# A change to a kernel

A Trainium2 kernel in raw Bass for eight cores. Each change is traced through the code before it is run; then its result is given, and at the end why.

## The inputs

The reference program's inputs, by name, type and shape, before any split over the cores:

~~~text
L0_attn_x: float32 [2, 2048, 256]
L0_attn_wq: float32 [256, 256]
L0_attn_bq: float32 [256]
L0_attn_wu: float32 [256, 256]
L0_attn_bu: float32 [256]
L0_ffn_ln_gamma: float32 [256]
L0_ffn_ln_beta: float32 [256]
L0_ffn_fc1_q: int32 [256, 1024]
L0_ffn_fc1_scales: float32 [2, 1024]
L0_ffn_fc1_bias: float32 [1024]
L0_ffn_fc2_q: int32 [1024, 256]
L0_ffn_fc2_scales: float32 [8, 256]
L0_ffn_fc2_bias: float32 [256]
~~~

## The kernel

This version passes the check below. Parts that the changes do not touch are left out, as marked.

~~~python
from contextlib import ExitStack
import numpy as np
import concourse.bass as bass
import concourse.mybir as mybir
F32 = mybir.dt.float32
F32R = mybir.dt.float32r
I32 = mybir.dt.int32
ALU = mybir.AluOpType
ACT = mybir.ActivationFunctionType
AX = mybir.AxisListType
NCORES = 8
P = 128
EMB = 256
HD = 16
CH = EMB // HD
ROWS = 512
GROUPS = ROWS // P
EH = EMB // P
PLACES = CH // EH
F = 1024
FC = F // P
EPS = 1e-5
SCALE = float(EMB) ** -0.5
# ... lines 24 to 27 left out
QT = 512
QS = P * CH // QT
VW = 32
# ... lines 31 to 44 stand in the diff
        return nc.dram_tensor(name, shape, dt, kind=kind).ap()
    n_columns = 5 * EH + FC + FC * EH + EH * FC
    x_rows = dram("x_rows", [GROUPS, P, EMB])
    x_cols = dram("x_cols", [EH, P, ROWS])
    wq_t = dram("wq_t", [P, EH, EMB])
    wu_t = dram("wu_t", [P, EH, EMB])
    fc1_q = dram("fc1_q", [P, EH * F], I32)
    fc2_q = dram("fc2_q", [P, FC * EMB], I32)
    columns = dram("columns", [P, n_columns])
    bq_row = dram("bq_row", [1, EMB])
    out_cols = dram("out_cols", [EH, P, ROWS], kind="ExternalOutput")
    with ExitStack() as ctx:
        def sb(name, shape, dt=F32):
            return ctx.enter_context(nc.sbuf_tensor(name, shape, dt))
        def sem(name):
            return ctx.enter_context(nc.semaphore(name))
        with ExitStack() as early:
# ... lines 62 to 72 stand in the diff
        queries = sb("queries", [P, GROUPS, PLACES, P], F32R)
        values = sb("values", [P, GROUPS, CH, VW])
        x_in = sb("x_in", [P, GROUPS, EMB])
        xT = sb("xT", [P, EH, ROWS])
        xn = sb("xn", [P, GROUPS, EMB])
        hn = sb("hn", [P, GROUPS, EMB])
        xnT = sb("xnT", [P, EH, ROWS])
        hT = sb("hT", [P, EH, ROWS])
        hT_hi = sb("hT_hi", [P, EH, ROWS], F32R)
        hT_lo = sb("hT_lo", [P, EH, ROWS], F32R)
        wq_sb = sb("wq_sb", [P, EH, EMB])
        wu_sb = sb("wu_sb", [P, EH, EMB])
        w1_hi = sb("w1_hi", [P, EH * F], F32R)
# ... lines 86 to 94 stand in the diff
        y_pre = sb("y_pre", [P, 3, ROWS])
        u = sb("u", [P, EH, ROWS])
        b2_half = sb("b2_half", [P, EH])
        s2_quarter = sb("s2_quarter", [P, EH, FC])
        ident = sb("ident", [P, P])
# ... lines 100 to 104 left out
        ln_half = sb("ln_half", [P, GROUPS])
        ln_rstd = sb("ln_rstd", [P, GROUPS])
# ... lines 107 to 113 stand in the diff
        excess = sb("excess", [P, 3])
        excess_top = sb("excess_top", [P, 1])
        excess_all = sb("excess_all", [1, 1])
        wide = sb("wide", [1, 1], I32)
        rden = sb("rden", [P, QT // VW])
        res = sb("res", [P, 2, EH, P])
        acc_T = sb("acc_T", [P, QT])
# ... lines 121 to 126 left out
        row_max = q_hi[:, 0, 1, 0:CHUNKS].bitcast(F32)
        neg = q_hi[0:CHUNKS, 1, 0, :].bitcast(F32)
        neg_hi = q_lo[0:CHUNKS, 0, 0, :]
        neg_lo = q_lo[0:CHUNKS, 0, 1, :]
        gate = hn[:, :, :].rearrange("p g e -> p (g e)").rearrange("p (h n) -> p h n", h=EH)
# ... lines 132 to 136 left out
            return cols[:, at - n:at]
        bq_c, bu_c, gamma_c, beta_c, b2_c = (column(EH) for _ in range(5))
# ... lines 139 to 147 stand in the diff
        w_loaded = [sem("w1_loaded"), sem("w2_loaded")]
        late_loaded = sem("late_loaded")
# ... lines 150 to 168 left out
        queries0_ready = sem("queries0_ready")
        keys0_ready = sem("keys0_ready")
# ... lines 171 to 173 left out
        stacked = [None] + [sem(f"stacked{g}") for g in range(1, GROUPS)]
        q_sq_ready = sem("q_sq_ready")
        values_ready = sem("values_ready")
        length2_ready = sem("length2_ready")
        own_top_ready = sem("own_top_ready")
        own_diag_ready = sem("own_diag_ready")
        tops_in_psum = sem("tops_in_psum")
        head_top_ready = sem("head_top_ready")
        shift_ready = sem("shift_ready")
        neg_ready = sem("neg_ready")
# ... lines 184 to 190 left out
        side_free = sem("side_free")
# ... lines 192 to 204 left out
        scored = sem("scored")
        exped = sem("exped")
        pv_done = sem("pv_done")
        acc_turned = sem("acc_turned")
# ... lines 209 to 212 left out
        s_saved = sem("s_saved")
# ... lines 214 to 217 left out
        rowmax_scored = sem("rowmax_scored")
        rowmax_reduced = sem("rowmax_reduced")
        row_max_ready = sem("row_max_ready")
        row_max_turned = sem("row_max_turned")
        block = ctx.enter_context(nc.Block())
        PARTS = [slice(0, 1), slice(1, GROUPS)]
        def rows_of(g):
            return slice(g * P, (g + 1) * P)
        def rows_of_part(n):
            return slice(PARTS[n].start * P, PARTS[n].stop * P)
        SIDE = CHECK + 1
        def side_count(again, n):
            return SIDE + n - FC1 + 1 if again else n + 1
        def group_count(again, g):
            return again * GROUPS + g
        def shift_rows(g):
            return (y_hi if g < 2 else y_lo)[0:2, (g % 2) * FC // 2:(g % 2 + 1) * FC // 2, :]\
# ... lines 235 to 246 stand in the diff
            sp.dma_start(wq_sb[:, :, :], wq_t).then_inc(wq_loaded, 16)
            sp.dma_start(bq_sb[:, :], bq_row).then_inc(bq_loaded, 16)
# ... lines 249 to 251 left out
            sp.dma_start(w1_int[:, :], fc1_q).then_inc(w_loaded[0], 16)
            sp.dma_start(w2_int[:, :], fc2_q).then_inc(w_loaded[1], 16)
            sp.dma_start(wu_sb[:, :, :], wu_t).then_inc(late_loaded, 16)
            sp.dma_start(xT[:, :, :], x_cols.rearrange("h p n -> p h n")).then_inc(late_loaded, 16)
            def stack(g, part, key_place, query_place):
                flat = part[:, g - 1, :, :].bitcast(F32)
                for copy in range(COPIES):
                    for place in key_place:
                        start = copy * K_ROWS + place * HD
                        sp.dma_start(keys[start:start + HD, g, :, :].bitcast(F32)
                                     .rearrange("d (c h) n -> d c (h n)", h=EH),
                                     flat.rearrange("p h n -> p (h n)")).then_inc(stacked[g], 16)
                    for place in query_place:
                        start = copy * K_ROWS + place * HD
                        sp.dma_start(queries[start:start + HD, g, :, :].bitcast(F32), flat[:, copy, :])\
                            .then_inc(stacked[g], 16)
# ... lines 268 to 299 left out
        def _(pool):
            pool.memset(ident[:, :], 0.0).then_inc(ident_ready, 1)
# ... lines 302 to 305 left out
            pool.memset(values[:, :, :, HD:VW], 1.0).then_inc(value_ones_ready, 1)
            pool.wait_ge(ones_ready, 1)
            pool.tensor_scalar(ones_r[:, :], ones[0:2, :], 1.0, 0.0, ALU.mult, ALU.add).then_inc(ones_r_ready, 1)
            def square(g):
                pool.wait_ge(values_ready, g + 1)
                pool.tensor_tensor(q_sq[:, g, :].rearrange("p (c d) -> p c d", d=HD), values[:, g, :, 0:HD],
                                   values[:, g, :, 0:HD], ALU.mult).then_inc(q_sq_ready, 1)
            def round_weights(n):
                pool.wait_ge(w_loaded[n], 16)
                pool.tensor_scalar((w1_hi, w2_hi)[n][:, :], (w1_int, w2_int)[n][:, :], -128.0, 1.0,
                                   ALU.add, ALU.mult).then_inc(w_hi_ready, 1)
            pool.wait_ge(q0_hi_ready, 1)
# ... lines 318 to 324 stand in the diff
                pool.wait_ge(q_hi_ready, h + 1)
                pool.tensor_tensor(q_lo[:, :, h, :], q_cols[:, :, h, :], q_hi[:, :, h, :].bitcast(F32), ALU.subtract)\
                    .then_inc(q_lo_ready, 1)
            for h in range(EH):
# ... lines 329 to 334 stand in the diff
                pool.wait_ge(hT_hi_ready, h + 1)
                pool.tensor_tensor(hT_lo[:, h, :], hT[:, h, :], hT_hi[:, h, :].bitcast(F32), ALU.subtract)\
                    .then_inc(hT_lo_ready, 1)
            round_weights(1)
            def feed_forward(again):
                for f in range(FC):
                    n = again * FC + f
                    pool.wait_ge(y_ready, n + 1)
                    pool.tensor_scalar(y_hi[:, f, :], y[f % 2], 1.0, 0.0, ALU.mult, ALU.add).then_inc(y_hi_ready, 1)
# ... lines 344 to 354 left out
            def finish(again):
                for g in range(GROUPS - 1):
                    n = group_count(again, g)
                    pool.wait_ge(s_saved, EH * (n + 1))
                    if again * 2 + g >= 2:
                        pool.wait_ge(stored[g % 2], 16 * (again * 2 + g // 2))
                    pool.tensor_tensor(res[:, g % 2, :, :], s_cols[:, g, :, :], gate[:, :, rows_of(g)], ALU.mult)\
                        .then_inc(gated, 1)
                    pool.wait_ge(gated, again * (GROUPS - 1) + g + 1)
                    pool.tensor_tensor(res[:, g % 2, :, :], res[:, g % 2, :, :], xT[:, :, rows_of(g)], ALU.add)\
                        .then_inc(res_ready, 1)
# ... lines 366 to 371 left out
            with pool.If(is_wide):
                feed_forward(1)
                pool.wait_ge(gate_ready, 2 * GROUPS)
                finish(1)
        @block.scalar
        def _(act):
# ... lines 378 to 384 stand in the diff
                           .to_broadcast([P, CH, 2 * COPIES, HD]), ACT.Copy).then_inc(key_hi_spread, 1)
            act.wait_ge(q0_lo_ready, 1)
            act.activation(query_rows[:, :, 1, :, :], q0_lo[:, :, :].bitcast(F32).unsqueeze(2)
# ... lines 388 to 394 stand in the diff
                act.wait_ge(side_free, side_count(again, FC1 + EH * f + EH - 1))
                if n >= 2:
                    act.wait_ge(y_ready, n - 1)
                act.activation(y_tanh[f % 2], y_pre[:, f % 3, :], ACT.Tanh, scale=0.5).then_inc(y_tanh_ready, 1)
# ... lines 399 to 420 stand in the diff
            with act.If(is_wide):
                for f in range(FC):
# ... lines 423 to 430 stand in the diff
                count = 0
                def link(ins):
# ... lines 433 to 472 left out
            def save_values(g, source):
                return dve.tensor_copy(values[:, g, :, 0:HD].rearrange("p (c h) d -> p h c d", h=EH),
                                       source.rearrange("p (h d c) -> p h c d", h=EH, d=HD))
# ... lines 476 to 479 left out
            def own_tops(first, last):
                dve.wait_ge(length2_ready, last)
                dve.tensor_reduce(own_top[:, first:last], length2[:, first:last, :], AX.X, ALU.max).then_inc(own_top_ready, 1)
                dve.wait_ge(own_top_ready, min(first, 1) + 1)
                for g in range(first, last):
                    dve.tensor_scalar(own_diag[:, max(g - 1, 0), :], ident[:, :], own_top[:, g:g + 1], None, ALU.mult)\
                        .then_inc(own_diag_ready, 1)
            def head_shifts(first, last, source):
                dve.tensor_reduce(head_top[:, first:last], source.rearrange("p (g n) -> p g n", n=P), AX.X, ALU.max)\
                    .then_inc(head_top_ready, 1)
                dve.wait_ge(head_top_ready, min(first, 1) + 1)
                dve.tensor_scalar(shift[:, first:last], head_top[:, first:last], -SCALE, None, ALU.mult)\
                    .then_inc(shift_ready, 1)
# ... lines 493 to 508 stand in the diff
            lengths(0)
            dve.wait_ge(ident_ready, 2)
# ... lines 511 to 517 stand in the diff
            head_shifts(0, 1, top0_ps)
            for i in range(1, 4):
                save_keys0(i)
            for _ in rest:
                pass
            dve.wait_ge(cols_loaded, 16)
            dve.tensor_scalar(b2_half[:, :], b2_c, 0.5, None, ALU.mult).then_inc(halves_ready, 1)
            dve.tensor_scalar(s2_quarter[:, :, :].rearrange("p h f -> p (h f)"), s2_c, 0.25, None, ALU.mult)\
# ... lines 526 to 531 left out
            def turn_h(h):
                n = TURN_H + h
                dve.wait_ge(side_in_psum, n + 1)
                dve.tensor_scalar(hT[:, h, :], bank_of(0, n), gamma_c[:, h:h + 1], beta_c[:, h:h + 1],
                                  ALU.mult, ALU.add).then_inc(side_free, 1)
# ... lines 537 to 549 left out
            def hidden(again, f):
# ... lines 551 to 554 left out
                dve.scalar_tensor_tensor(out=y[f % 2], in0=y_tanh[f % 2], scalar=1.0, in1=y_pre[:, f % 3, :],
                                         op0=ALU.add, op1=ALU.mult).then_inc(y_ready, 1)
            def seed_u(again):
# ... lines 558 to 560 left out
                for h in range(EH):
                    dve.tensor_scalar(u[:, h, :], xnT[:, h, :], b2_half[:, h:h + 1], None, ALU.add).then_inc(u_seeded, 1)
            def add_z(again, h, f):
# ... lines 564 to 567 left out
                else:
                    dve.wait_ge(side_free, side_count(again, n - 1))
                dve.scalar_tensor_tensor(out=u[:, h, :], in0=bank_of(again, n), scalar=s2_quarter[:, h, f:f + 1],
                                         in1=u[:, h, :], op0=ALU.mult, op1=ALU.add).then_inc(side_free, 1)
            def clamp_u(again, h):
                dve.wait_ge(side_free, side_count(again, FC2 + FC * (h + 1) - 1))
                dve.tensor_scalar(gate_den[:, h, :], u[:, h, :], LARGEST_EXP, -LARGEST_EXP, ALU.min, ALU.max)\
                    .then_inc(clamped_ready, 1)
# ... lines 576 to 582 stand in the diff
                    dve.wait_ge(attn_ready, EH * n)
                blocks = QT // VW // EH
                for k in range(EH):
                    columns_of_half = slice(k * QT // EH, (k + 1) * QT // EH)
                    dve.transpose(acc_T[:, columns_of_half], acc_ps[g % 2][:, columns_of_half]).then_inc(acc_turned, 1)
                tokens = acc_T.rearrange("p (t d) -> p t d", d=VW)
                for k in range(EH):
                    mine = slice(k * blocks, (k + 1) * blocks)
                    dve.wait_ge(acc_turned, EH * n + k + 1)
                    dve.reciprocal(rden[:, mine], tokens[:, mine, HD]).then_inc(rden_ready, 1)
                if n:
                    dve.wait_ge(attn_T_ready, EH * n)
                for k in range(EH):
                    mine = slice(k * blocks, (k + 1) * blocks)
                    dve.wait_ge(rden_ready, EH * n + k + 1)
                    dve.tensor_tensor(attn[:, k, :].rearrange("p (s m d) -> p s m d", m=2, d=HD),
                                      tokens[:, mine, 0:HD].rearrange("p (m s) d -> p s m d", m=2),
                                      rden[:, mine].rearrange("p (m s) -> p s m", m=2).unsqueeze(3)
                                      .to_broadcast([P, blocks // 2, 2, HD]), ALU.mult).then_inc(attn_ready, 1)
                if n:
                    dve.wait_ge(s_in_psum, EH * n)
# ... lines 604 to 609 stand in the diff
                else:
# ... lines 611 to 613 left out
                for h in range(EH):
                    dve.wait_ge(s_in_psum, EH * n + h + 1)
                    s_part, bias = s_place(g, h), bu_c[:, h:h + 1]
                    if g < GROUPS - 1:
                        dve.tensor_scalar(s_cols[:, g, h, :], s_part, bias, None, ALU.add).then_inc(s_saved, 1)
                    else:
                        dve.scalar_tensor_tensor(out=s_cols[:, g, h, :], in0=s_part, scalar=bias, in1=gate[:, h, rows_of(g)],
                                                 op0=ALU.add, op1=ALU.mult).then_inc(s_saved, 1)
                if g == GROUPS - 1:
                    for h in range(EH):
                        dve.wait_ge(s_saved, EH * n + h + 1)
                        dve.tensor_tensor(res[:, g % 2, h, :], s_cols[:, g, h, :], xT[:, h, rows_of(g)], ALU.add)\
                            .then_inc(last_res_ready, 1)
            def excesses(part):
# ... lines 628 to 633 left out
                dve.tensor_reduce(excess_top[:, :], length2[:, :, :], AX.XY, ALU.max).then_inc(excess_ready, 1)
                dve.wait_ge(excess_ready, 3)
                dve.tensor_scalar(excess[:, 0:2], w_top[:, :], 1.0 / EXACT_INTEGER, None, ALU.mult).then_inc(excess_ready, 1)
                dve.tensor_scalar(excess[:, 2:3], excess_top[:, :], SCALE / BOUND_LIMIT, None, ALU.mult)\
                    .then_inc(excess_ready, 1)
                dve.wait_ge(excess_ready, 5)
                dve.tensor_reduce(excess_top[:, :], excess[:, :], AX.X, ALU.max).then_inc(excess_ready, 1)
# ... lines 641 to 651 stand in the diff
                        h = n - TURN_X
                        dve.wait_ge(side_in_psum, n + 1)
                        dve.tensor_copy(xnT[:, h, rows_of_part(1)], bank_of(0, n)[:, 0:LATER * P]).then_inc(xnT_ready[1], 1)
                        dve.wait_ge(xnT_ready[1], h + 1)
                        dve.sem_inc(side_free, 1)
                    elif n < ROWS_Q:
# ... lines 658 to 662 left out
                        dve.sem_inc(side_free, 1)
                    elif n < TURN_H:
                        groups = (1, 2) if n == ROWS_Q else (3,)
                        dve.wait_ge(side_in_psum, n + 1)
                        for i, q in enumerate(groups):
                            save_values(q, bank_of(0, n)[:, i * EMB:(i + 1) * EMB]).then_inc(values_ready, 1)
                        dve.wait_ge(values_ready, groups[-1] + 1)
                        dve.sem_inc(side_free, 1)
# ... lines 671 to 685 left out
                    else:
# ... lines 687 to 689 left out
                        dve.sem_inc(side_free, 1)
# ... lines 691 to 699 left out
                    if n == FC2 + FC:
                        excesses(2)
                    if n >= FC2 and (n - FC2 + 1) % FC == 0:
                        clamp_u(0, (n - FC2) // FC)
                for g in range(GROUPS):
                    if t == SIDE_SLOTS[FC2 + FC] + 2 + g:
# ... lines 706 to 718 stand in the diff
                seed_u(1)
                for f in range(FC):
# ... lines 721 to 731 left out
                for t in range(CHUNKS):
                    for h in range(2):
                        dve.wait_ge(rowmax_scored, 2 * t + h + 1)
                        dve.tensor_reduce(half_max[:, t, h:h + 1], score_ps[h][:, :], AX.X, ALU.max)\
                            .then_inc(rowmax_reduced, 1)
# ... lines 737 to 749 stand in the diff
                for h in range(EH):
                    mm = pe.transpose(place[:, h * P:(h + 1) * P], q_cols[:, g - 1, h, :], ident[:, :])
                return mm
            def keep_warm(place, times):
                for _ in range(times):
# ... lines 755 to 766 stand in the diff
                mm = pe.matmul(place, ones[:, :], own_diag[:, 0:last - first, :].rearrange("p g n -> p (g n)"),
# ... lines 768 to 788 stand in the diff
            pe.wait_ge(query_hi_spread, 1)
            pe.wait_ge(query_lo_spread, 1)
# ... lines 791 to 805 stand in the diff
                else:
                    w1, w2, parts = [w1_hi] * 2, [w2_hi] * 2, [1, 0]
                if n < PROJECT_Q:
# ... lines 809 to 835 stand in the diff
                        pe.wait_ge(hT_hi_ready, EH)
# ... lines 837 to 843 stand in the diff
                    if n == FC2:
                        pe.wait_ge(w_hi_ready, 2)
# ... lines 846 to 858 stand in the diff
                    mm = pe.matmul(target[:, b * QT:(b + 1) * QT], keys[half, g, c, :],
                                   queries[half, g, 4 * h:4 * h + 4, :].rearrange("p c n -> p (c n)"),
                                   start=True, stop=not shifted)
                if shifted:
# ... lines 863 to 887 stand in the diff
                    if not again:
                        pe.wait_ge(values_ready, g + 1)
                        if g == 0:
                            pe.wait_ge(value_ones_ready, 1)
                        pe.wait_ge(side_free, len([s for s in SIDE_SLOTS if s < t]))
# ... lines 893 to 902 stand in the diff
            def project(again, g):
# ... lines 904 to 909 stand in the diff
                            mm = pe.matmul(s_place(g, h), wu_sb[:, k, h * P:(h + 1) * P], attn_T[:, k, :],
                                           start=(k == 0), stop=(k == EH - 1))
                    mm.then_inc(s_in_psum, EH)
                else:
                    for k in range(EH):
                        pe.wait_ge(attn_T_ready, EH * n + k + 1)
                        for h in range(EH):
                            mm = pe.matmul(s_place(g, h), wu_sb[:, k, h * P:(h + 1) * P], attn_T[:, k, :],
                                           start=(k == 0), stop=(k == EH - 1))
# ... lines 919 to 940 stand in the diff
            with pe.If(is_wide):
                pe.wait_ge(s_saved, EH * GROUPS)
                pe.wait_ge(w_lo_ready, 1)
                for n in range(FC1, FC2):
                    side(1, n)
                pe.wait_ge(w_lo_ready, 2)
                for n in range(FC2, CHECK):
                    side(1, n)
                for t in range(CHUNKS):
# ... lines 950 to 958 stand in the diff
                attention(1)
    return nc
def kernel(L0_attn_x, L0_attn_wq, L0_attn_bq, L0_attn_wu, L0_attn_bu, L0_ffn_ln_gamma, L0_ffn_ln_beta,
# ... lines 962 to 982 left out
    for core in range(NCORES):
# ... lines 984 to 986 left out
    done = run_bass_kernel_spmd(nc, in_maps, core_ids=list(range(NCORES)))
    rows = [done.results[core]["out_cols"].reshape(EMB, ROWS).T for core in range(NCORES)]
    return np.ascontiguousarray(np.concatenate(rows, axis=0).reshape(shape))
~~~

## The check

Each version is built for the chip and then run in the instruction-level simulator with its race detector on. The run must end, and the outputs must be finite and agree with the reference within bounds. A version can fail by a data race, a semaphore race, a deadlock, NaN or inf, wrong values, a read of memory that it has not written, or a refusal by the build. The simulator fills memory that was never written with NaN and refuses most reads of bytes that still belong to an earlier tile. The race detector takes semaphore waits and drains, with what follows from them, as order. Queue order serves between TensorE's matmuls and transposes, except in the row-tile case below; on another engine it does not order a compute instruction's write after an earlier compute instruction's read, whatever the distance. It also counts as data races, when nothing orders them, two engines on one PSUM bank and 32-partition quadrant, reads included; two matmuls from different row tiles of one tiling mode into one bank and quadrant; and two Pool instructions in which different Q7 cores both read or both write the same 16 partitions, the cores being counted from each operand's start partition. A wait on an engine's compute instruction covers its earlier compute instructions. Most reads of SBUF or PSUM bytes last written under another tensor's name are refused, padding included.

## Change 1, to the kernel above

~~~diff
--- before.py
+++ after.py
@@ -31,14 +31,51 @@
 K_ROWS = 4 * HD
 COPIES = P // K_ROWS
 LATER = GROUPS - 1
-WARM = (34, 6, 6, 10, 18)
+WARM = (34, 6, 6, 18)
 HIDDEN_STEPS = 6
-RING = 3
+REST_STEPS = 10
+RING = 9
+SCORE_SLOTS = 3
 CHUNKS = GROUPS * CH
 NEWTON = 3
 TURN_X, PROJECT_Q, ROWS_Q, TURN_H, TOP, FC1, FC2 = 0, 2, 4, 6, 8, 9, 9 + EH * FC
 CHECK = FC2 + EH * FC
-SIDE_SLOTS = [t for t in range(CHUNKS) if t < CH or t % CH >= 5][:CHECK + 1]
+PROJECT_AT = 4
+SIDE_SLOTS = [t for t in range(CHUNKS) if 2 <= t % CH <= CH - 2 and (t < CH or t % CH != PROJECT_AT)][:CHECK + 1]
+def score_units():
+    sizes = ([2, 1] * 10 + [2], [1] + [2, 1] * 10 + [1])
+    units, half = [], 0
+    for g in range(GROUPS):
+        for size in sizes[g % 2]:
+            units.append((half, size))
+            half += size
+    return units
+UNITS = score_units()
+UNIT_OF = {first + i: k for k, (first, size) in enumerate(UNITS) for i in range(size)}
+LAST_UNIT_OF_SLOT_BEFORE = [max([UNIT_OF[n - SCORE_SLOTS] for n in range(first, first + size) if n >= SCORE_SLOTS], default=None)
+                            for first, size in UNITS]
+def passes():
+    batches, batch = [[0]], []
+    for k in range(1, len(UNITS)):
+        batch.append(k)
+        if UNITS[k][1] == 2 or k + 1 == len(UNITS) or (len(batch) == 2 and UNITS[batch[0]][1] == 1):
+            batches.append(batch)
+            batch = []
+    order, t = [], 0
+    for batch in batches:
+        last = t
+        while last < CHUNKS and UNIT_OF[2 * last + 1] <= batch[-1] - 2:
+            last += 1
+        order.append((batch, list(range(t, last))))
+        t = last
+    order.append(([], list(range(t, CHUNKS))))
+    return order
+PASSES = passes()
+SCORED_BEFORE = {t: max(k for batch, _ in PASSES[:i + 1] for k in batch) for i, (_, chunks) in enumerate(PASSES) for t in chunks}
+for first, size in UNITS:
+    assert first % RING + size <= RING and first % SCORE_SLOTS + size <= SCORE_SLOTS
+for n in range(RING, 2 * CHUNKS):
+    assert SCORED_BEFORE[(n - RING) // 2] < UNIT_OF[n]
 def build_program():
     nc = bass.Bass("TRN2", target_bir_lowering=False, num_devices=NCORES)
     def dram(name, shape, dt=F32, kind="ExternalInput"):
@@ -62,11 +99,15 @@
             w1_again = early.enter_context(nc.sbuf_tensor("w1_again", [P, EH * F], I32))
             w2_again = early.enter_context(nc.sbuf_tensor("w2_again", [P, FC * EMB], I32))
             w_lo = early.enter_context(nc.sbuf_tensor("w_lo", [P, FC * EMB], F32R))
+            key_rows = early.enter_context(nc.sbuf_tensor("key_rows", [P, CH, 2 * COPIES, 2, HD], F32R))
+            query_rows = early.enter_context(nc.sbuf_tensor("query_rows", [P, CH, 2, 2, HD], F32R))
             w1_int = early.enter_context(nc.sbuf_tensor("w1_int", [P, EH * F], I32))
             w2_int = early.enter_context(nc.sbuf_tensor("w2_int", [P, FC * EMB], I32))
-            key_rows = early.enter_context(nc.sbuf_tensor("key_rows", [P, CH, 2 * COPIES, 2, HD], F32R))
-            query_rows = early.enter_context(nc.sbuf_tensor("query_rows", [P, CH, 2, 2, HD], F32R))
-        ring = sb("ring", [P, RING, CH * P])
+            q0_hi = early.enter_context(nc.sbuf_tensor("q0_hi", [P, CH, HD], F32R))
+            q0_lo = early.enter_context(nc.sbuf_tensor("q0_lo", [P, CH, HD], F32R))
+            q_cols = early.enter_context(nc.sbuf_tensor("q_cols", [P, LATER, EH, P], F32))
+            own_diag = early.enter_context(nc.sbuf_tensor("own_diag", [P, LATER, P], F32))
+        ring = sb("ring", [P, RING, 2 * QT])
         y_hi = sb("y_hi", [P, FC, ROWS], F32R)
         y_lo = sb("y_lo", [P, FC, ROWS], F32R)
         keys = sb("keys", [P, GROUPS, CH, P], F32R)
@@ -86,9 +127,6 @@
         w2_hi = sb("w2_hi", [P, FC * EMB], F32R)
         cols = sb("cols", [P, n_columns])
         bq_sb = sb("bq_sb", [1, EMB])
-        q0_hi = sb("q0_hi", [P, CH, HD], F32R)
-        q0_lo = sb("q0_lo", [P, CH, HD], F32R)
-        q_cols = sb("q_cols", [P, LATER, EH, P])
         q_hi = sb("q_hi", [P, LATER, EH, P], F32R)
         q_lo = sb("q_lo", [P, LATER, EH, P], F32R)
         q_sq = sb("q_sq", [P, GROUPS, EMB])
@@ -107,7 +145,6 @@
         ln_tmp = sb("ln_tmp", [P, GROUPS])
         length2 = sb("length2", [P, GROUPS, CH])
         own_top = sb("own_top", [P, GROUPS])
-        own_diag = sb("own_diag", [P, LATER, P])
         head_top = sb("head_top", [P, GROUPS])
         shift = sb("shift", [P, GROUPS])
         w_top = sb("w_top", [P, 2])
@@ -139,9 +176,11 @@
         b1_c = column(FC)
         s1_c = column(FC * EH).rearrange("p (f k) -> p f k", k=EH)
         s2_c = column(EH * FC)
-        PA, PB, PC, PD = [ctx.enter_context(nc.psum_tensor(f"pair{i}", [P, 2 * QT], F32)) for i in range(4)]
-        score_ps = [PA, PB, PC]
-        acc_ps = [PD[:, 0:QT], PD[:, QT:2 * QT]]
+        scores_ps = ctx.enter_context(nc.psum_tensor("scores", [P, SCORE_SLOTS * 2 * QT], F32))
+        accs_ps = ctx.enter_context(nc.psum_tensor("accs", [P, 2 * QT], F32))
+        score_ps = [scores_ps[:, i * 2 * QT:(i + 1) * 2 * QT] for i in range(SCORE_SLOTS)]
+        acc_ps = [accs_ps[:, 0:QT], accs_ps[:, QT:2 * QT]]
+        bank = [scores_ps[:, i * QT:(i + 1) * QT] for i in range(2 * SCORE_SLOTS)]
         x_loaded = [sem(f"x_loaded{g}") for g in range(GROUPS)]
         wq_loaded = sem("wq_loaded")
         cols_loaded = sem("cols_loaded")
@@ -235,12 +274,10 @@
                 .rearrange("r f n -> r (f n)").rearrange("r (c b n) -> r b c n", b=COPIES, n=P)
         STACKS = 2 * COPIES * 4
         def s_place(g, h):
-            return acc_ps[g % 2][:, h * P:(h + 1) * P] if g < GROUPS - 1 else PA[:, h * QT:h * QT + P]
-        def query_bank(i):
-            return (PC[:, 0:QT], PD[:, 0:QT])[i]
-        def key_bank(i):
-            return (PC[:, QT:2 * QT], PD[:, QT:2 * QT], PC[:, 0:QT], PC[:, QT:2 * QT])[i]
-        q0_ps, top0_ps = PB[:, 0:EMB], PB[:, QT:QT + P]
+            return acc_ps[g % 2][:, h * P:(h + 1) * P] if g < GROUPS - 1 else bank[h][:, 0:P]
+        query_bank = [bank[4], acc_ps[0]]
+        key_bank = [bank[5], acc_ps[1], acc_ps[0], acc_ps[1]]
+        x0_ps, q0_ps, top0_ps = bank[0][:, 0:EH * P], bank[1][:, 0:EMB], bank[5][:, 0:P]
         @block.sync
         def _(sp):
             sp.dma_start(x_in[:, 0, :], x_rows[0]).then_inc(x_loaded[0], 16)
@@ -318,7 +355,6 @@
             pool.tensor_scalar(query_rows[:, :, 0, :, :], q0_hi[:, :, :].bitcast(F32).unsqueeze(2)
                                .to_broadcast([P, CH, 2, HD]), 1.0, 0.0, ALU.mult, ALU.add).then_inc(query_hi_spread, 1)
             square(0)
-            round_weights(0)
             def split_q(h):
                 pool.wait_ge(q_cols_ready, h + 1)
                 pool.tensor_scalar(q_hi[:, :, h, :], q_cols[:, :, h, :], 1.0, 0.0, ALU.mult, ALU.add).then_inc(q_hi_ready, 1)
@@ -329,6 +365,7 @@
                 split_q(h)
             for g in range(1, GROUPS):
                 square(g)
+            round_weights(0)
             for h in range(EH):
                 pool.wait_ge(side_free, side_count(0, TURN_H + h))
                 pool.tensor_scalar(hT_hi[:, h, :], hT[:, h, :], 1.0, 0.0, ALU.mult, ALU.add).then_inc(hT_hi_ready, 1)
@@ -378,7 +415,7 @@
             act.wait_ge(ones_ready, 1)
             act.activation(warm_exp[:, :], ones[:, 0:1], ACT.Exp)
             act.wait_ge(x0_turned, 1)
-            act.activation(xnT[:, :, rows_of(0)], PA[:, 0:EH * P].rearrange("p (h n) -> p h n", h=EH), ACT.Copy)\
+            act.activation(xnT[:, :, rows_of(0)], x0_ps.rearrange("p (h n) -> p h n", h=EH), ACT.Copy)\
                 .then_inc(xnT_ready[0], 1)
             act.wait_ge(q0_hi_ready, 1)
             act.activation(key_rows[:, :, :, 0, :], q0_hi[:, :, :].bitcast(F32).unsqueeze(2)
@@ -388,7 +425,7 @@
                            .to_broadcast([P, CH, 2, HD]), ACT.Copy).then_inc(query_lo_spread, 1)
             for i in range(2):
                 act.wait_ge(query_bank_turned, i + 1)
-                act.activation(queries[:, 0, i * 4:(i + 1) * 4, :].rearrange("p c n -> p (c n)"), query_bank(i), ACT.Copy)\
+                act.activation(queries[:, 0, i * 4:(i + 1) * 4, :].rearrange("p c n -> p (c n)"), query_bank[i], ACT.Copy)\
                     .then_inc(queries0_ready, 1)
             def tanh(again, f):
                 n = again * FC + f
@@ -399,22 +436,23 @@
             def exp_u(again, h):
                 act.wait_ge(clamped_ready, again * EH + h + 1)
                 act.activation(gate_den[:, h, :], gate_den[:, h, :], ACT.Exp, scale=-1.0).then_inc(exp_u_ready, 1)
-            def exponentials(again, t):
-                g, c = divmod(t, CH)
-                if not again and c == 0:
+            def exponential(again, k):
+                first, size = UNITS[k]
+                g = first // (2 * CH)
+                if not again and first % (2 * CH) == 0:
                     act.wait_ge(shift_ready, min(g, 1) + 1)
-                for h in range(2):
-                    half = 2 * t + h
-                    act.wait_ge(scored, again * 2 * CHUNKS + half + 1)
-                    act.activation(ring[:, t % RING, h * 2 * QT:(h + 1) * 2 * QT], score_ps[half % 3][:, :], ACT.Exp,
-                                   bias=0.0 if again else shift[:, g:g + 1], scale=SCALE).then_inc(exped, 1)
-            for t in range(CHUNKS):
-                exponentials(0, t)
+                act.wait_ge(scored, again * len(UNITS) + k + 1)
+                slot, place = first % SCORE_SLOTS, first % RING
+                act.activation(ring[:, place:place + size, :].rearrange("p s n -> p (s n)"),
+                               scores_ps[:, slot * 2 * QT:(slot + size) * 2 * QT], ACT.Exp,
+                               bias=0.0 if again else shift[:, g:g + 1], scale=SCALE).then_inc(exped, 1)
+            for k in range(len(UNITS)):
+                exponential(0, k)
                 for f in range(FC):
-                    if t == SIDE_SLOTS[FC1 + EH * f + 1] + 1:
+                    if k == SCORED_BEFORE[SIDE_SLOTS[FC1 + EH * f + 1]] + 1:
                         tanh(0, f)
                 for h in range(EH):
-                    if t == SIDE_SLOTS[FC2 + FC * (h + 1) - 1] + 2:
+                    if k == SCORED_BEFORE[SIDE_SLOTS[FC2 + FC * (h + 1) - 1]] + 2:
                         exp_u(0, h)
             act.wait_ge(wide_ready, 1)
             is_wide = act.value_load(wide[0:1, 0:1])
@@ -423,8 +461,8 @@
                     tanh(1, f)
                 for h in range(EH):
                     exp_u(1, h)
-                for t in range(CHUNKS):
-                    exponentials(1, t)
+                for k in range(len(UNITS)):
+                    exponential(1, k)
         @block.vector
         def _(dve):
             def layer_norm(src, dst, groups, step, loaded, done):
@@ -493,16 +531,16 @@
             for _ in layer_norm(x_in, xn, PARTS[0], ln_step[0], x_loaded, xn_ready[0]):
                 pass
             rest = layer_norm(x_in, xn, PARTS[1], ln_step[1], x_loaded, xn_ready[1])
-            for _ in range(2 * LATER):
+            for _ in range(2 * LATER + REST_STEPS):
                 next(rest)
             dve.wait_ge(q0_in_psum, 1)
             by_place = q0_ps.rearrange("p (h d c) -> p c h d", h=EH, d=HD)
             dve.tensor_copy(q0_hi[:, :, :].rearrange("p (c h) d -> p c h d", h=EH), by_place).then_inc(q0_hi_ready, 1)
+            save_values(0, q0_ps).then_inc(values_ready, 1)
             dve.wait_ge(q0_hi_ready, 1)
             dve.tensor_tensor(q0_lo[:, :, :].rearrange("p (c h) d -> p c h d", h=EH), by_place,
                               q0_hi[:, :, :].bitcast(F32).rearrange("p (c h) d -> p c h d", h=EH), ALU.subtract)\
                 .then_inc(q0_lo_ready, 1)
-            save_values(0, q0_ps).then_inc(values_ready, 1)
             dve.wait_ge(q0_lo_ready, 1)
             dve.tensor_copy(key_rows[:, :, :, 1, :], q0_lo[:, :, :].bitcast(F32).unsqueeze(2)
                             .to_broadcast([P, CH, 2 * COPIES, HD])).then_inc(key_lo_spread, 1)
@@ -511,7 +549,7 @@
             own_tops(0, 1)
             def save_keys0(i):
                 dve.wait_ge(key_bank_turned, i + 1)
-                dve.tensor_copy(keys[:, 0, i * 4:(i + 1) * 4, :].rearrange("p c n -> p (c n)"), key_bank(i))\
+                dve.tensor_copy(keys[:, 0, i * 4:(i + 1) * 4, :].rearrange("p c n -> p (c n)"), key_bank[i])\
                     .then_inc(keys0_ready, 1)
             save_keys0(0)
             dve.wait_ge(tops_in_psum, 1)
@@ -576,7 +614,7 @@
             def gate_reciprocal(again, h, g):
                 dve.wait_ge(gate_den_ready, again * EH + h + 1)
                 dve.reciprocal(gate[:, h, rows_of(g)], gate_den[:, h, rows_of(g)]).then_inc(gate_rec_ready, 1)
-            def finish(again, g):
+            def normalise(again, g):
                 n = group_count(again, g)
                 dve.wait_ge(pv_done, n + 1)
                 if n:
@@ -604,6 +642,8 @@
                 for k in range(EH):
                     dve.wait_ge(attn_ready, EH * n + k + 1)
                     dve.transpose(attn_T[:, k, :], attn[:, k, :]).then_inc(attn_T_ready, 1)
+            def save_s(again, g):
+                n = group_count(again, g)
                 if g < GROUPS - 1:
                     if again:
                         dve.wait_ge(gated, (GROUPS - 1) * again)
@@ -641,11 +681,13 @@
             for t in range(CHUNKS):
                 g, c = divmod(t, CH)
                 if g and c == 0:
-                    finish(0, g - 1)
+                    normalise(0, g - 1)
                     if g == 1:
                         seed_u(0)
                     if g < 3:
                         excesses(g - 1)
+                if g and c == PROJECT_AT:
+                    save_s(0, g - 1)
                 if t in SIDE_SLOTS:
                     n = SIDE_SLOTS.index(t)
                     if n < PROJECT_Q:
@@ -706,13 +748,14 @@
                         gate_reciprocal(0, 0, g)
                     if t == SIDE_SLOTS[-1] + 3:
                         gate_reciprocal(0, 1, g)
-            finish(0, GROUPS - 1)
+            normalise(0, GROUPS - 1)
+            save_s(0, GROUPS - 1)
             dve.wait_ge(wide_ready, 1)
             is_wide = dve.value_load(wide[0:1, 0:1])
             with dve.If(is_wide):
                 def rest_of_weights(n):
                     dve.wait_ge(w_loaded[n], 32)
-                    dve.scalar_tensor_tensor(out=w_lo[:, :], in0=(w1_int, w2_int)[n][:, :], scalar=-128.0,
+                    dve.scalar_tensor_tensor(out=w_lo[:, :], in0=(w1_again, w2_again)[n][:, :], scalar=-128.0,
                                              in1=(w1_hi, w2_hi)[n][:, :].bitcast(F32), op0=ALU.add, op1=ALU.subtract)\
                         .then_inc(w_lo_ready, 1)
                 rest_of_weights(0)
@@ -737,13 +780,14 @@
                 dve.wait_ge(rowmax_reduced, 2 * CHUNKS)
                 dve.tensor_reduce(row_max[:, :], half_max[:, :, :], AX.X, ALU.max).then_inc(row_max_ready, 1)
                 dve.wait_ge(row_max_turned, 1)
-                dve.tensor_scalar(neg_hi[:, :], PC[0:CHUNKS, 0:P], -1.0, None, ALU.mult).then_inc(neg_ready, 1)
-                dve.tensor_scalar(neg[:, :], PC[0:CHUNKS, 0:P], -1.0, None, ALU.mult).then_inc(row_max_turned, 1)
+                dve.tensor_scalar(neg_hi[:, :], score_ps[2][0:CHUNKS, 0:P], -1.0, None, ALU.mult).then_inc(neg_ready, 1)
+                dve.tensor_scalar(neg[:, :], score_ps[2][0:CHUNKS, 0:P], -1.0, None, ALU.mult).then_inc(row_max_turned, 1)
                 dve.wait_ge(row_max_turned, 2)
                 dve.wait_ge(neg_ready, 1)
                 dve.tensor_tensor(neg_lo[:, :], neg[:, :], neg_hi[:, :].bitcast(F32), ALU.subtract).then_inc(neg_ready, 1)
                 for g in range(GROUPS):
-                    finish(1, g)
+                    normalise(1, g)
+                    save_s(1, g)
         @block.tensor
         def _(pe):
             def turn_q(g, place):
@@ -755,12 +799,12 @@
                     pe.transpose(place[:, 0:P], ident[:, :], ident[:, :])
             def turn_queries0(i):
                 for c in range(4 * i, 4 * i + 4):
-                    mm = pe.transpose(query_bank(i)[:, (c % 4) * P:(c % 4 + 1) * P], query_rows[:, 2 * c:2 * c + 2, :, :, :]
+                    mm = pe.transpose(query_bank[i][:, (c % 4) * P:(c % 4 + 1) * P], query_rows[:, 2 * c:2 * c + 2, :, :, :]
                                       .bitcast(F32).rearrange("p c l r d -> p (c l r d)"), ident[:, :])
                 mm.then_inc(query_bank_turned, 1)
             def turn_keys0(i):
                 for t in range(4 * i, 4 * i + 4):
-                    mm = pe.transpose(key_bank(i)[:, (t % 4) * P:(t % 4 + 1) * P], key_rows[:, t, :, :, :].bitcast(F32)
+                    mm = pe.transpose(key_bank[i][:, (t % 4) * P:(t % 4 + 1) * P], key_rows[:, t, :, :, :].bitcast(F32)
                                       .rearrange("p r l d -> p (r l d)"), ident[:, :])
                 mm.then_inc(key_bank_turned, 1)
             def head_tops(first, last, place):
@@ -768,21 +812,21 @@
                                start=True, stop=True)
                 return mm
             pe.wait_ge(ident_ready, 2)
-            keep_warm(PD, WARM[0])
+            keep_warm(accs_ps, WARM[0])
             pe.wait_ge(xn_ready[0], 1)
             for h in range(EH):
-                mm = pe.transpose(PA[:, h * P:(h + 1) * P], xn[:, 0, h * P:(h + 1) * P], ident[:, :])
+                mm = pe.transpose(x0_ps[:, h * P:(h + 1) * P], xn[:, 0, h * P:(h + 1) * P], ident[:, :])
             mm.then_inc(x0_turned, 1)
             pe.wait_ge(ones_ready, 1)
             pe.wait_ge(bq_loaded, 16)
             pe.matmul(q0_ps, ones[0:1, :], bq_sb[:, :], start=True, stop=False)
-            keep_warm(PD, WARM[1])
+            keep_warm(accs_ps, WARM[1])
             pe.wait_ge(wq_loaded, 16)
             pe.wait_ge(xnT_ready[0], 1)
             for k in range(EH):
                 mm = pe.matmul(q0_ps, xnT[:, k, rows_of(0)], wq_sb[:, k, :], start=False, stop=(k == EH - 1))
             mm.then_inc(q0_in_psum, 1)
-            keep_warm(PD, WARM[2])
+            keep_warm(accs_ps, WARM[2])
             pe.wait_ge(key_hi_spread, 1)
             pe.wait_ge(key_lo_spread, 1)
             turn_keys0(0)
@@ -791,15 +835,16 @@
             turn_queries0(0)
             turn_queries0(1)
             turn_keys0(1)
-            pe.wait_ge(own_diag_ready, 1)
-            pe.wait_ge(values_ready, 1)
-            head_tops(0, 1, top0_ps).then_inc(tops_in_psum, 1)
-            keep_warm(PA, WARM[3])
             def side(again, n):
-                bank = acc_ps[1 if again else (SIDE_SLOTS[n] // CH + 1) % 2]
+                place = acc_ps[1 if again else (SIDE_SLOTS[n] // CH + 1) % 2]
                 done = side_count(again, n)
                 if n:
                     pe.wait_ge(side_free, done - 1)
+                if not again and SIDE_SLOTS[n] >= CH:
+                    g, c = divmod(SIDE_SLOTS[n], CH)
+                    pe.wait_ge(acc_turned, EH * g)
+                    if c > PROJECT_AT:
+                        pe.wait_ge(s_saved, EH * g)
                 if again:
                     w1, w2 = [w_lo, w_lo, w1_hi, w1_hi], [w_lo, w_lo, w2_hi, w2_hi]
                     parts = [1, 0, 1, 0]
@@ -809,27 +854,27 @@
                     h = n - TURN_X
                     pe.wait_ge(xn_ready[1], LATER)
                     if n == 0:
-                        pe.wait_ge(keys0_ready, 2)
+                        pe.wait_ge(keys0_ready, 4)
                     for i in range(LATER):
-                        mm = pe.transpose(bank[:, i * P:(i + 1) * P], xn[:, 1 + i, h * P:(h + 1) * P], ident[:, :])
+                        mm = pe.transpose(place[:, i * P:(i + 1) * P], xn[:, 1 + i, h * P:(h + 1) * P], ident[:, :])
                 elif n < ROWS_Q:
                     h = n - PROJECT_Q
                     pe.wait_ge(xnT_ready[1], EH)
                     for k in range(EH):
-                        mm = pe.matmul(bank[:, 0:LATER * P], wq_sb[:, k, h * P:(h + 1) * P], xnT[:, k, rows_of_part(1)],
+                        mm = pe.matmul(place[:, 0:LATER * P], wq_sb[:, k, h * P:(h + 1) * P], xnT[:, k, rows_of_part(1)],
                                        start=(k == 0), stop=(k == EH - 1))
                 elif n < TURN_H:
                     pe.wait_ge(q_cols_ready, EH)
                     for i, g in enumerate((1, 2) if n == ROWS_Q else (3,)):
-                        mm = turn_q(g, bank[:, i * EMB:(i + 1) * EMB])
+                        mm = turn_q(g, place[:, i * EMB:(i + 1) * EMB])
                 elif n < TOP:
                     h = n - TURN_H
                     pe.wait_ge(hn_ready, GROUPS)
                     for g in range(GROUPS):
-                        mm = pe.transpose(bank[:, g * P:(g + 1) * P], hn[:, g, h * P:(h + 1) * P], ident[:, :])
+                        mm = pe.transpose(place[:, g * P:(g + 1) * P], hn[:, g, h * P:(h + 1) * P], ident[:, :])
                 elif n == TOP:
                     pe.wait_ge(own_diag_ready, GROUPS)
-                    mm = head_tops(1, GROUPS, bank[:, 0:LATER * P])
+                    mm = head_tops(1, GROUPS, place[:, 0:LATER * P])
                 elif n < FC2:
                     f, k = divmod(n - FC1, EH)
                     if n == FC1:
@@ -837,7 +882,7 @@
                         pe.wait_ge(hT_lo_ready, EH)
                         pe.wait_ge(w_hi_ready, 1)
                     for i, (w, lo) in enumerate(zip(w1, parts)):
-                        mm = pe.matmul(bank, w[:, k * F + f * P:k * F + (f + 1) * P], (hT_hi, hT_lo)[lo][:, k, :],
+                        mm = pe.matmul(place, w[:, k * F + f * P:k * F + (f + 1) * P], (hT_hi, hT_lo)[lo][:, k, :],
                                        start=(i == 0), stop=(i == len(parts) - 1))
                 elif n < CHECK:
                     h, f = divmod(n - FC2, FC)
@@ -846,13 +891,13 @@
                     pe.wait_ge(y_hi_ready, again * FC + f + 1)
                     pe.wait_ge(y_lo_ready, again * FC + f + 1)
                     for i, (w, lo) in enumerate(zip(w2, parts)):
-                        mm = pe.matmul(bank, w[:, f * EMB + h * P:f * EMB + (h + 1) * P], (y_hi, y_lo)[lo][:, f, :],
+                        mm = pe.matmul(place, w[:, f * EMB + h * P:f * EMB + (h + 1) * P], (y_hi, y_lo)[lo][:, f, :],
                                        start=(i == 0), stop=(i == len(parts) - 1))
                 else:
                     pe.wait_ge(excess_ready, 6)
-                    mm = pe.transpose(bank[0:1, 0:P], excess_top[:, :], ident[:, :])
+                    mm = pe.transpose(place[0:1, 0:P], excess_top[:, :], ident[:, :])
                 mm.then_inc(side_in_psum, 1)
-            def score(target, done, t, h, shifted):
+            def score(target, t, h, shifted):
                 g, c = divmod(t, CH)
                 for b in range(COPIES):
                     half = slice(b * K_ROWS, (b + 1) * K_ROWS)
@@ -863,25 +908,24 @@
                     for b in range(COPIES):
                         mm = pe.matmul(target[:, b * QT:(b + 1) * QT], ones_r[:, :], shift_rows(g)[:, b, 4 * h:4 * h + 4, :],
                                        start=False, stop=True)
-                mm.then_inc(done, 1)
-            def scores(again, t):
-                g, c = divmod(t, CH)
-                if not again and g and c == 0:
-                    pe.wait_ge(stacked[g], 16 * STACKS)
-                if not again and not g and c < 4:
-                    if c == 0:
-                        pe.wait_ge(queries0_ready, 1)
-                        pe.wait_ge(keys0_ready, 1)
-                    else:
-                        pe.wait_ge(keys0_ready, 4)
-                for h in range(2):
-                    half = again * 2 * CHUNKS + 2 * t + h
-                    if not again and t == 0 and h == 1:
-                        pe.wait_ge(queries0_ready, 2)
-                        pe.wait_ge(head_top_ready, 1)
-                    if half >= 3:
-                        pe.wait_ge(exped, half - 2)
-                    score(score_ps[(2 * t + h) % 3], scored, t, h, again)
+                return mm
+            def score_unit(again, k):
+                first, size = UNITS[k]
+                if LAST_UNIT_OF_SLOT_BEFORE[k] is not None:
+                    pe.wait_ge(exped, again * len(UNITS) + LAST_UNIT_OF_SLOT_BEFORE[k] + 1)
+                for half in range(first, first + size):
+                    t, h = divmod(half, 2)
+                    g, c = divmod(t, CH)
+                    if not again and g == 0:
+                        pe.wait_ge(keys0_ready, c // 4 + 1)
+                        if t == 0:
+                            pe.wait_ge(queries0_ready, h + 1)
+                        if k == 1:
+                            pe.wait_ge(head_top_ready, 1)
+                    elif not again and c == 0 and h == 0:
+                        pe.wait_ge(stacked[g], 16 * STACKS)
+                    mm = score(score_ps[half % SCORE_SLOTS], t, h, again)
+                mm.then_inc(scored, 1)
             def weigh(again, t):
                 g, c = divmod(t, CH)
                 if c == 0:
@@ -893,10 +937,10 @@
                     n = group_count(again, g)
                     if n >= 2:
                         pe.wait_ge(s_saved, EH * (n - 1))
-                pe.wait_ge(exped, again * 2 * CHUNKS + 2 * t + 2)
+                pe.wait_ge(exped, again * len(UNITS) + UNIT_OF[2 * t + 1] + 1)
                 for q in range(QS):
                     mm = pe.matmul(acc_ps[g % 2][q * VW:(q + 1) * VW, :], values[:, g, c, :],
-                                   ring[:, t % RING, q * QT:(q + 1) * QT], start=(c == 0), stop=(c == CH - 1),
+                                   ring[:, (2 * t + q // 2) % RING, q % 2 * QT:(q % 2 + 1) * QT], start=(c == 0), stop=(c == CH - 1),
                                    skip_group_check=True)
                 if c == CH - 1:
                     mm.then_inc(pv_done, 1)
@@ -904,6 +948,8 @@
                 pe.wait_ge(late_loaded, 32)
                 n = group_count(again, g)
                 if g < GROUPS - 1:
+                    if not again:
+                        pe.wait_ge(side_free, len([s for s in SIDE_SLOTS if s < (g + 1) * CH + PROJECT_AT]))
                     pe.wait_ge(attn_T_ready, EH * (n + 1))
                     for h in range(EH):
                         for k in range(EH):
@@ -919,22 +965,31 @@
                             if k == EH - 1:
                                 mm.then_inc(s_in_psum, 1)
             def attention(again):
-                scores(again, 0)
-                if not again:
-                    turn_keys0(2)
-                    turn_keys0(3)
-                for t in range(CHUNKS):
-                    if t + 1 < CHUNKS:
-                        scores(again, t + 1)
-                    if not again and t in SIDE_SLOTS:
-                        if t > CH and t % CH == 5:
-                            pe.wait_ge(s_saved, EH * (t // CH))
-                        side(again, SIDE_SLOTS.index(t))
-                    weigh(again, t)
-                    if t % CH == 3 and t >= CH:
-                        project(again, t // CH - 1)
-                keep_warm(PC, WARM[4])
+                for i, (batch, chunks) in enumerate(PASSES):
+                    for k in batch:
+                        score_unit(again, k)
+                    if i == 0 and not again:
+                        pe.wait_ge(own_diag_ready, 1)
+                        head_tops(0, 1, top0_ps).then_inc(tops_in_psum, 1)
+                        pe.wait_ge(queries0_ready, 2)
+                        turn_keys0(2)
+                        pe.wait_ge(keys0_ready, 2)
+                        turn_keys0(3)
+                    for t in chunks:
+                        first = t == chunks[0]
+                        if first:
+                            side_of(again, t)
+                        weigh(again, t)
+                        if not first:
+                            side_of(again, t)
+                keep_warm(score_ps[2], WARM[3])
                 project(again, GROUPS - 1)
+            def side_of(again, t):
+                g, c = divmod(t, CH)
+                if g and c == PROJECT_AT:
+                    project(again, g - 1)
+                elif not again and t in SIDE_SLOTS:
+                    side(again, SIDE_SLOTS.index(t))
             attention(0)
             pe.wait_ge(wide_ready, 1)
             is_wide = pe.value_load(wide[0:1, 0:1])
@@ -950,9 +1005,9 @@
                     for h in range(2):
                         if t:
                             pe.wait_ge(rowmax_reduced, 2 * t + h - 1)
-                        score(score_ps[h], rowmax_scored, t, h, False)
+                        score(score_ps[h], t, h, False).then_inc(rowmax_scored, 1)
                 pe.wait_ge(row_max_ready, 1)
-                pe.transpose(PC[0:CHUNKS, 0:P], row_max[:, :], ident[:, :]).then_inc(row_max_turned, 1)
+                pe.transpose(score_ps[2][0:CHUNKS, 0:P], row_max[:, :], ident[:, :]).then_inc(row_max_turned, 1)
                 pe.wait_ge(ones_r_ready, 1)
                 pe.wait_ge(shift_stacked, 16 * 4)
                 pe.wait_ge(side_free, side_count(1, CHECK - 1))
~~~

### Trace

1. The diff, hunk by hunk.
 - Constants: RING becomes 9 half-chunk slots; SCORE_SLOTS=3; new UNITS, PASSES, SCORED_BEFORE, asserts; SIDE_SLOTS redefined.
 - Early SBUF: key_rows and query_rows move ahead of w1_int; q0_hi, q0_lo, q_cols, own_diag become early tensors; ring is [P, 9, 1024].
 - PSUM: four pairs become `scores_ps` (6 banks) and `accs_ps` (2 banks), with `bank[0..5]`; places for x0, q0, top0, query_bank and key_bank are remapped.
 - Pool: round_weights(0) moves later.
 - ACT: one exponential per unit of one or two halves; exped and scored count units; tanh and exp_u positions move.
 - DVE: finish splits into normalise and save_s; layer-norm steps and save_values move; w_lo reads w1_again/w2_again.
 - PE: side waits acc_turned and s_saved; keys0_ready waits are rearranged; scores becomes score_unit; attention runs PASSES; project moves to c==4.

2. Units. Even groups give 21 units, odd groups 22, each covering 32 halves; 86 units in all. u0=(0,2), u1=(2,1), u2=(3,2), u3=(5,1), u4=(6,2). Group 1 starts at half 32 (slot 2, size 1), then 33 (slot 0, size 2). Group 2 starts at half 64: slot 1, ring place 1, size 2; later size-2 units land on places 4 and 7, and 7+2=9. Group 3 has half 97 at place 7. Both range asserts hold.

3. Passes. `batches` is [0], [1,2], [3,4], ..., [39,40], [41,42], [43], [44,45], ..., [84,85]. Chunks follow `UNIT_OF[2 * last + 1] <= batch[-1] - 2`. Pass 0: 0<=-2 is false, so no chunks. Pass 1: UNIT_OF[1]=0<=0, UNIT_OF[3]=2 fails, so [0]. Pass 2: limit 2, so [1]. Pass 3: limit 4, UNIT_OF[5]=3 and UNIT_OF[7]=4, so [2,3]. Batch [43] has limit 41 and UNIT_OF[63]=42, so no chunks; `chunks[0]` is evaluated only inside the loop, so that is harmless.

4. Can an exponential overwrite a ring slot still being read? n=9 needs chunk 0, SCORED_BEFORE 2 < UNIT_OF[9]=6. n=71 needs chunk 31, 45 < 47. PE issues that weigh before the unit, and ACT waits `scored`, so the unit's increment covers the weigh. Closed.

5. Early overlap, in bytes: w1_again 0, w2_again 8192, w_lo 16384, key_rows 24576, query_rows 32768 to 36864; ring is 9*4096=36864, exactly these. w1_int and w2_int sit at 36864 to 53248, exactly y_hi. q0_hi, q0_lo, q_cols, own_diag sit at 53248 to 59904, under y_lo. Does exp of u4 (ring 6 and 7) hit key_rows while turn_keys0(3) reads them? Its `scored` wait is for a PE instruction issued after turn_keys0(3). Closed. y_lo follows the FC1 matmuls, which PE issues after turn_q and the TOP matmul; the Pool reads of q_cols end before hT_lo, which FC1 waits for through the Pool's increments. Closed as far as the printed writers go.

6. Space. Ring grows by 12288 and 6656 bytes leave the permanent set, a net 5632. Several allocations (lines 100 to 104 and 121 to 126) are left out, so the total cannot be formed.

7. Score banks at the start. u0 writes banks 0 to 3; x0_ps (bank 0) was read by ACT before xnT_ready[0], q0_ps (bank 1) by DVE before key_lo_spread, and PE waits for both. u1 writes banks 4 and 5: queries0_ready>=2, keys0_ready>=1 and `if k == 1: pe.wait_ge(head_top_ready, 1)` cover query_bank[0], key_bank[0] and top0_ps. Closed.

8. Accumulator banks at the start. `key_bank = [bank[5], acc_ps[1], acc_ps[0], acc_ps[1]]`, so turn_keys0(2) fills acc_ps[0] and turn_keys0(3) fills acc_ps[1]. PE in pass 0: u0, head_tops, queries0_ready 2 (query_bank[1]=acc_ps[0] free), turn_keys0(2), keys0_ready 2 (acc_ps[1] free), turn_keys0(3). These fills are guarded. DVE later copies acc_ps[0] out in save_keys0(2), incrementing keys0_ready to 3.
 Which line keeps weigh(0), whose target is `acc_ps[g % 2]` = acc_ps[0] with start=True, behind that copy? Before the change, scores(again, 1) waited `keys0_ready, 4` ahead of weigh(0). Now pass 1 runs u1 (t=1) and u2 (t=1, 2), each waiting `c // 4 + 1` = 1. Then weigh(0) waits values_ready 1, value_ones_ready 1, side_free 0 (no slot below 0) and exped UNIT_OF[1]+1=1; `n >= 2` is false. side_of(0) does nothing.

9. Does exped>=1 carry the copy transitively? ACT's u0 exponential waits `shift_ready, 1` and scored 1. DVE order is save_keys0(0), wait tops_in_psum, head_shifts(0, 1, top0_ps), then `for i in range(1, 4): save_keys0(i)`. shift_ready therefore precedes save_keys0(1), and says nothing of save_keys0(2). The largest keys0_ready value PE has waited for is 2, before turn_keys0(3). The wait for 4 stands in side n==0, whose slot is SIDE_SLOTS[0]=2, in pass 3, after weigh(0) and weigh(1). No printed wait orders the acc_ps[0] read against weigh(0)'s writes.
 The conflict covers the same bytes: save_keys0(2) reads all 512 columns on 128 partitions, weigh(0) writes four 32-partition tiles of all 512. The Trainium skill's PSUM page says TensorE and VectorE on one bank and quadrant at once collide, and that software must order them. This stays open.

10. Remaining places. Sides in groups 1 to 3 wait `acc_turned, EH * g`, and past c=4 `s_saved, EH * g`; project waits side_free for slots below its chunk and attn_T_ready. These match DVE's normalise at c==0 and save_s at c==4. For weigh at c==0 of g>=1, side_free counts slots of earlier groups, and those sides used acc_ps[g%2]. Closed.
 Deadlock: tanh follows unit SCORED_BEFORE+1, the first unit of the next nonempty batch, scored before that pass's sides; a DVE wait on it does not hold PE from scoring it. SIDE_SLOTS ends at t=55, and 55+3=58 is inside 64. The w1_again read sits only in the wide path.

11. Weighing. Step 9 gives an unordered read and write of acc_ps[0] in the first group, present on every schedule because no semaphore joins them, even where real timing keeps them apart. Wrong keys would only follow if weigh(0) truly ran ahead. A space refusal remains possible but unsupported. The forecast is a data race on that PSUM bank.

Verdict before the run: it fails with a data race (chance of passing: 8 in 100).

### Result

The version failed with a data race.

~~~text
PsumBankConflict: PSUM bank conflict (core 0): PE WRITE(accs) and the earlier DVE READ(accs) both use PSUM bank 6, partitions 0-31, and nothing orders them: the earlier instruction is DVE instruction #40 and engine PE is only synchronized with DVE instructions through #39.
Prior Instruction I-809 : DVE TensorCopy out=[dt.float32r@keys_set+1024:[[8192, 128], [1, 512]]] in=[dt.float32@accs_set:[[1024, 128], [1, 512]]]  update:S[keys0_ready]++1
Current Instruction I-1799 :  PE Matmult out=[dt.float32@accs_set:[[1024, 32], [1, 512]]] in=[dt.float32@ring_set:[[9216, 128], [1, 512]], dt.float32@values_set:[[2048, 128], [1, 32]]] start_tensor_calc=True stop_tensor_calc=False tile_size=(128, 32) tile_position=(0, 0) 
~~~

## Trying a fix

Steps 8 and 9 found it. DVE instruction #40, I-809, is save_keys0(2); I-1799 is weigh(0)'s first matmul on bank 6, acc_ps[0]. PE is synchronized only through #39, save_keys0(1). weigh(0) needs `keys0_ready` at 3; side 0 already waits for 4 before acc_ps[1].

~~~diff
--- before.py
+++ after.py
@@ -934,4 +934,5 @@
                         if g == 0:
                             pe.wait_ge(value_ones_ready, 1)
+                            pe.wait_ge(keys0_ready, 3)
                         pe.wait_ge(side_free, len([s for s in SIDE_SLOTS if s < t]))
                     n = group_count(again, g)
~~~

The third `keys0_ready` increment belongs to save_keys0(2), so all four tiles of weigh(0) now follow its read. No deadlock comes from the wait: head_tops and both remaining turn_keys0 calls are issued in pass 0, and DVE needs nothing from weigh(0) to reach that copy. Space already sufficed for the run. The remaining risk is a later fault that this early stop hid, such as one in the overlaid early tensors or the left-out lines. Chance of passing: 77 in 100.

The patched version passed the check.

The run confirms that order after `save_keys0(2)` was what this check lacked; the patched version was not run on a chip. The patch cures the fault. It takes the count of the last copy out of `acc_ps[0]` and leaves the copy out of `acc_ps[1]` free to overlap the first weighing. As PE issues in order, the wait also holds the score units behind `weigh(0)` until that copy is done. No part of the change goes.

## Why change 1 failed

TensorE and VectorE accesses to one PSUM bank and quadrant need an order that software supplies, as the Trainium skill's PSUM page states. Before the change, `scores(again, 1)` waited for all four key copies, and `key_bank(2)` lay in `PC`, away from the accumulators. A chip can be harmed: an overlap raises `PSUM_COLLISION` and mostly gives the reader wrong data, and a matmul ahead of the copy would overwrite keys not yet copied.

The trace in hindsight. The forecast was right, and by the real cause. Step 8 decided it by looking for the wait that kept the weighing behind the copy and finding that the old one was gone. Step 9 then showed that `exped` carries nothing past `shift_ready`. The message and the patched version's pass bear both out.

Recounted, the 86 units, the batches, the ring test 45 < 47, the early bytes up to 59904 and the last side slot 55 agree with the code. One sentence of step 10 is too wide: the sides counted before the weighing at c==0 are those of all earlier groups, and for g of 2 or more not all of them used `acc_ps[g%2]`, since the sides of group g-2 used the other bank. The count still covers the sides of group g-1, which did use it, so that closing stands.

Step 6 was left open on left-out allocations; the program was built, so space was no obstacle. Step 5's `y_lo` closing and step 10's deadlock test rest partly on left-out lines; the patched version's pass settles both for the checker, on the path that the check ran.

To carry over. When a change moves a staging transpose into a PSUM bank that a later matmul writes, or rearranges the waits around such a bank, check that the matmul's first write is ordered after the last copy out of that bank, by a direct wait or by a chain of waits, and not only after an earlier copy.
